# A change to a kernel

A Trainium2 kernel in raw Bass. Each change is traced through the code before it is run; then its result is given, and at the end why.

## The inputs

From the reference program:

~~~python
kernel_name = 'mk_adj_resnorm_d2_adj_r2_9432c3'
~~~

The reference program's inputs, by name, type and shape:

~~~text
x: float32 [5120, 64]
adj: float32 [5120, 5120]
L0_gnn_W_u: float32 [64, 64]
L0_gnn_diag_u: float32 [2048]
L0_gnn_par_u: float32 [2]
L0_gnn_W_i: float32 [64, 64]
L0_gnn_diag_i: float32 [3072]
L0_gnn_par_i: float32 [2]
L0_gnn_ln_gamma: float32 [64]
L0_gnn_ln_beta: float32 [64]
L1_gnn_W: float32 [64, 64]
L1_gnn_b: float32 [64]
~~~

## The kernel

This version passes the check below. Parts that the changes do not touch are left out, as marked.

~~~python
import concourse.bass as bass
from concourse import mybir
from contextlib import ExitStack
N = 5120
F = 64
P = 128
NB = N // P
JW = 512
JB = JW // P
NJ = N // JW
CB = 4
NQ = NB // CB
GB = 8
NG = NB // GB
RES = 2
USERS = 2048 // P
HS = NG * JB
Q32 = 32
NS = 9
UNITS = 2
UQ = 4
SPARE = NB // CB * RES - NS
T_GROUPS = 7
ACT_MOVES = [(a, c) for a in range(4) for c in range(4) if (a + c) % 2]
POOL_MOVES = [(a, c) for a in range(4) for c in range(4) if (a + c) % 2 == 0]
ACT_COPIES = [(a, d) for a in range(4) for d in range(1, 4) if (a + d) % 2]
DVE_COPIES = [(a, d) for a in range(4) for d in range(1, 4) if (a + d) % 2 == 0]
EPS = 1e-5
FIRST_CUTS = ([0, 1, 2, 3, 4, 5], [6, 7, 8, 9])
CUTS = ([0, 1, 2, 3, 8, 9], [4, 5, 6, 7])
WARM = 4
def build(nc, x, adj, W_u, diag_u, par_u, W_i, diag_i, par_i, gamma, beta, W1, b1, out):
    f32 = mybir.dt.float32
    bf16 = mybir.dt.bfloat16
    ALU = mybir.AluOpType
    ACT = mybir.ActivationFunctionType
    AX = mybir.AxisListType.X
    x_rows = x.rearrange("(b p) f -> p b f", p=P)
    out_rows = out.rearrange("(b p) f -> p b f", p=P)
    adj_rows = adj.rearrange("(b p) j -> p b j", p=P)
    ctx = ExitStack()
    with ctx:
        def sb(name, shape, dt=f32):
            return ctx.enter_context(nc.sbuf_tensor(name, shape, dt))
        def sem(name):
            return ctx.enter_context(nc.semaphore(name))
# ... lines 47 to 50 left out
        WB = CB // RES
        X = sb("X", [P, NB, F])
        E = sb("E", [P, NB, F])
        T = [sb(f"T{i}", [P, JB, 4, F]) for i in range(2)]
        before = T[1][:, :, :, :].rearrange("p b d f -> p (b d f)")
        after = T[0][:, :, :, :].rearrange("p b d f -> p (b d f)")
        zeros = before[:, 0:256].bitcast(bf16)
        WM = before[:, 256:256 + 3 * P].rearrange("p (w n) -> p w n", n=P)
        diag = before[0:NB, 640:640 + P]
        W_out = sb("W_out", [P, P])
        Y = [after[:, i * GB * F:(i + 1) * GB * F].rearrange("p (b f) -> p b f", f=F) for i in range(2)]
# ... lines 62 to 66 left out
        spare = [v.rearrange("p (b j) -> p b j", b=CB) for v in eighths]
        turn = [sb(f"turn{i}", [P, JW]) for i in range(2)]
        C = sb("C", [P, GB, F])
# ... lines 70 to 73 left out
        ident = sb("ident", [P, P])
        centre = sb("centre", [P, P])
        pairs = sb("pairs", [P, 2])
        gamma_col = sb("gamma_col", [P, 1])
# ... lines 78 to 81 left out
        beta_b = sb("beta_b", [P, F])
        bias_b = sb("bias_b", [P, F])
# ... lines 84 to 87 left out
        dinv = sb("dinv", [P, NB])
        mask = scale
        rsum = sb("rsum", [P, GB])
        var = sb("var", [P, GB])
        std = sb("std", [P, GB])
# ... lines 93 to 98 left out
        psum = ctx.enter_context(nc.psum_tensor("psum", [P, 8, 512], f32))
        bank = [psum[:, i, :] for i in range(8)]
        acc = psum[:, 0:4, :]
        half = [slice(0, F), slice(F, 2 * F)]
# ... lines 103 to 106 left out
        o_turn = [bank[4 + i][:, 0:JB * F].rearrange("p (b f) -> p b f", f=F) for i in range(2)]
# ... lines 108 to 111 left out
        x_loaded = [sem(f"x_loaded{g}") for g in range(NG)]
        consts_loaded = sem("consts_loaded")
        scales_loaded = sem("scales_loaded")
        weights_loaded = [sem(f"weights_loaded{i}") for i in range(3)]
# ... lines 116 to 123 left out
        spare_loaded = [sem(f"spare_loaded{i}") for i in range(SPARE)]
        chunk_summed = sem("chunk_summed")
        chunk_cut = sem("chunk_cut")
        moved_act = sem("moved_act")
        moved_pool = sem("moved_pool")
        unit_used = sem("unit_used")
        turned_used = sem("turned_used")
        chunk_swept = sem("chunk_swept")
        out_stored = [sem(f"out_stored{i}") for i in range(2)]
        pool_chain = sem("pool_chain")
        weights_zeroed = sem("weights_zeroed")
# ... lines 135 to 151 left out
        h_done = sem("h_done")
# ... lines 153 to 155 left out
        hh_ready = sem("hh_ready")
# ... lines 157 to 162 left out
        std_h_ready = sem("std_h_ready")
        std_y_ready = sem("std_y_ready")
# ... lines 165 to 170 left out
        oT_ready = sem("oT_ready")
        o_turned = sem("o_turned")
        o_read = sem("o_read")
# ... lines 174 to 179 left out
        finish_chain = sem("finish_chain")
        def feat(v, n=GB):
            return v[:, :].unsqueeze(1).to_broadcast([P, n, F])
        def rows(v, n=GB, f=F):
            return v.unsqueeze(2).to_broadcast([P, n, f])
        def chunk(step, q):
            return slot[(step * NQ + q) % NS]
        def loads_before(i):
            return len(range(i, NJ * NQ, NS))
        def cuts_by(c):
            first, then = FIRST_CUTS if c < NQ else CUTS
            return c // NQ * NQ + (first + then).index(c % NQ) + 1
        def cuts_of(step, qs):
            return max(cuts_by(step * NQ + q) for q in qs)
        def resident(s, q):
            m = q + 1 if s == 0 else q
            if s == 0 or q == 0:
                return spare[m], spare_loaded[m], 1
            i = ((NJ - RES + s) * NQ + q) % NS
            return slot[i][:, :, :], slot_loaded[i], loads_before(i)
        pair = [resident(m % RES, m // RES)[0].rearrange("p b j -> p (b j)").rearrange("p (b j) -> p b j", b=WB)
                for m in range(RES * NQ)]
        block = ctx.enter_context(nc.Block())
        @block.sync
        def _(sp):
            def load(view, landed, q, J):
                sp.dma_start(view, adj_rows[:, q * CB:(q + 1) * CB, J * JW:(J + 1) * JW]).then_inc(landed, 16)
            sp.dma_start(diag[0:USERS, :], diag_u.rearrange("(b p) -> b p", p=P)).then_inc(scales_loaded, 16)
            sp.dma_start(diag[USERS:NB, :], diag_i.rearrange("(b p) -> b p", p=P)).then_inc(scales_loaded, 16)
            sp.dma_start(par[:, 0:2], par_u.unsqueeze(0).to_broadcast([P, 2])).then_inc(scales_loaded, 16)
            sp.dma_start(par[:, 2:4], par_i.unsqueeze(0).to_broadcast([P, 2])).then_inc(scales_loaded, 16)
            for c in range(NJ * NQ):
                if c >= NS:
                    n = c - NS
                    if n % NQ == NQ - 1:
                        sp.wait_ge(t_done, n // NQ + 1)
                    else:
                        sp.wait_ge(chunk_summed, n // NQ * (NQ - 1) + n % NQ + 1)
                    sp.wait_ge(chunk_cut, cuts_by(n))
                load(slot[c % NS][:, :, :], slot_loaded[c % NS], c % NQ, (c // NQ + RES) % NJ)
            for m in range(SPARE):
                if m == 0:
                    sp.wait_ge(moved_act, NJ * len(ACT_MOVES))
                    sp.wait_ge(moved_pool, NJ * len(POOL_MOVES))
                elif m in (2, 5):
                    sp.wait_ge(h_done, 1 if m == 2 else 2)
                elif m == 9:
                    sp.wait_ge(h_done, 3)
                load(spare[m], spare_loaded[m], max(m - 1, 0), 1 if m == 0 else 0)
            for k in range(1, NJ // RES):
                for m in range(RES * NQ):
                    s, q = m % RES, m // RES
                    if k == 1 and q == NQ - 1:
                        sp.wait_ge(acc_done, s + 1)
                    elif k == 1:
                        sp.wait_ge(chunk_swept, m + 1)
                    else:
                        sp.wait_ge(chunk_swept, RES * (NQ - 1) + (k - 2) * RES * NQ + m + 1)
                    sp.dma_start(pair[m], adj_rows[:, m * WB:(m + 1) * WB, k * RES * JW:(k + 1) * RES * JW])\
                      .then_inc(resident(s, q)[1], 16)
        @block.gpsimd
        def _(pool):
            chain = [0]
            def link(ins):
                chain[0] += 1
                ins.then_inc(pool_chain, 1)
                pool.wait_ge(pool_chain, chain[0])
            def put(v, value, pattern, base):
                return nc.gpsimd.affine_select(out=v, in_=v, compare_op=ALU.not_equal, fill=value,
                                               base=base, pattern=pattern, channel_multiplier=1)
            for w in (WM[:, 0, :], WM[:, 2, :], W_out[:, :]):
                nc.gpsimd.memset(w, 0.0).then_inc(weights_zeroed, 1)
            link(nc.gpsimd.memset(ident[:, :], 0.0))
            put(ident[:, :], 1.0, [[-1, P]], 0).then_inc(ident_ready, 1)
            nc.gpsimd.memset(zeros, 0.0).then_inc(zeros_ready, 1)
            link(nc.gpsimd.memset(WM[:, 1, :], 0.0))
            for h in half:
                link(nc.gpsimd.memset(WM[h, 1, h], -1.0 / F))
            put(WM[:, 1, :], 1.0 - 1.0 / F, [[-1, P]], 0).then_inc(centre_ready, 1)
            nc.gpsimd.memset(eps_col[:, :], EPS).then_inc(eps_ready, 1)
            nc.gpsimd.memset(E[:, :, F - 1:F], 1.0).then_inc(ones_ready, 1)
            pool.wait_ge(centre_ready, 1)
            nc.gpsimd.tensor_copy(centre[:, :], WM[:, 1, :]).then_inc(centre_ready, 1)
            link(nc.gpsimd.memset(pairs[:, :], 0.0))
            for i, h in enumerate(half):
                nc.gpsimd.memset(pairs[h, i:i + 1], 1.0).then_inc(pairs_ready, 1)
                pool.wait_ge(pairs_ready, i + 1)
            link(nc.gpsimd.memset(fold[:, :], 0.0))
            link(put(fold[:, :], 1.0, [[-1, F]], 0))
            put(fold[:, :], 1.0, [[-1, F]], -F).then_inc(fold_ready, 1)
            link(nc.gpsimd.memset(fold_t[:, :], 0.0))
            link(nc.gpsimd.memset(fold_t[:, F - 1:F], -1.0))
            for h in range(2):
                link(put(fold_t[:, 0:F - 1], 1.0, [[-1, F - 1]], -h * F))
                link(put(fold_t[:, F - 1:F], 0.0, [[0, 1]], -(h * F + F - 1)))
                put(fold_t[:, F:F + 1], 1.0, [[0, 1]], -(h * F + F - 1)).then_inc(fold_ready, 1)
                pool.wait_ge(fold_ready, 2 + h)
            pool.wait_ge(consts_loaded, 16 * 4)
            for g in range(NG):
                pool.wait_ge(e_ready, g + 1)
                Xg = X[:, g * GB:(g + 1) * GB, :]
                link(nc.gpsimd.tensor_scalar(Xg, Xg, 2.0, None, ALU.mult))
                nc.gpsimd.tensor_tensor(Xg, Xg, feat(beta_b), ALU.add).then_inc(residual_ready, 1)
            pool.wait_ge(residual_ready, NG)
            moves = 0
            for step in range(NJ):
                pool.wait_ge(chunk_cut, cuts_of(step, (8, 9)))
                if step >= 1:
                    pool.wait_ge(turned_used, step)
                for a, c in POOL_MOVES:
                    nc.gpsimd.tensor_copy(turned[c * Q32:(c + 1) * Q32, a, :, :],
                                          cut_last[a * Q32:(a + 1) * Q32, c, :, :]).then_inc(moved_pool, 1)
                    moves += 1
                    pool.wait_ge(moved_pool, moves)
            for g in range(NG):
                Xg = X[:, g * GB:(g + 1) * GB, :]
                pool.wait_ge(rstd_ready, g + 1)
                nc.gpsimd.tensor_tensor(Xg, Xg, rows(rstd_y[:, g, :]), ALU.mult).then_inc(x1_ready, 1)
                pool.wait_ge(x1_ready, g + 1)
        @block.scalar
        def _(act):
            def load_x(g):
                act.dma_start(X[:, g * GB:(g + 1) * GB, :], x_rows[:, g * GB:(g + 1) * GB, :])\
                   .then_inc(x_loaded[g], 16)
            def load_w(i, to, w):
                for r in half:
                    act.dma_start(to[r, r], w).then_inc(weights_loaded[i], 16)
            load_x(0)
            act.wait_ge(weights_zeroed, 3)
            load_w(0, WM[:, 0, :], W_u)
            load_x(1)
            load_w(1, WM[:, 2, :], W_i)
            for g in range(2, NG):
                load_x(g)
            for v, d in ((beta_b, beta), (bias_b, b1)):
                act.dma_start(v[:, :], d.unsqueeze(0).to_broadcast([P, F])).then_inc(consts_loaded, 16)
            for h in half:
                act.dma_start(gamma_col[h, :], gamma.rearrange("(f o) -> f o", o=1)).then_inc(consts_loaded, 16)
            load_w(2, W_out, W1)
            act.wait_ge(eps_ready, 1)
            nc.scalar.activation(std_h[0][:, 0:1], eps_col[:, :], ACT.Sqrt)
            for g in range(NG):
# ... lines 322 to 325 left out
            def spread_T(step):
                act.wait_ge(t_ready, 2 * step + 1)
                for a, d in ACT_COPIES:
                    c = (a + d) % 4
                    nc.scalar.activation(T[step % 2][a * Q32:(a + 1) * Q32, :, d, :],
                                         T[step % 2][c * Q32:(c + 1) * Q32, :, 0, :], ACT.Copy).then_inc(spread_act, 1)
            def move(step):
                act.wait_ge(chunk_cut, cuts_of(step, (8, 9)))
                if step >= 1:
                    act.wait_ge(turned_used, step)
                for a, c in ACT_MOVES:
                    nc.scalar.activation(turned[c * Q32:(c + 1) * Q32, a, :, :],
                                         cut_last[a * Q32:(a + 1) * Q32, c, :, :], ACT.Copy).then_inc(moved_act, 1)
# ... lines 339 to 344 left out
            def h_sums(g):
                if g < NG - 1:
                    return acc[:, :, g * P:(g + 1) * P].rearrange("p a (k r) -> p a k r", r=Q32)
                return bank[4].rearrange("p (a k r) -> p a k r", k=CB, r=Q32)
            def copy_hT(g):
                act.wait_ge(h_done, 2 if g < NG - 1 else 3)
                if g == NG - 1:
                    act.wait_ge(h_turned, 1)
                nc.scalar.activation(hT[g].rearrange("p (k a r) -> p a k r", k=CB, r=Q32), h_sums(g),
                                     ACT.Copy).then_inc(hT_ready, 1)
            def square_h(g):
                if g == NG - 1:
                    act.wait_ge(h_summed, 1)
                nc.scalar.activation(hh[g].rearrange("p (k a r) -> p a k r", k=CB, r=Q32), h_sums(g),
                                     ACT.Square).then_inc(hh_ready, 1)
            def root_h(g):
                act.wait_ge(h_summed, g + 1)
                if g >= 2:
                    act.wait_ge(h_read, g - 1)
                nc.scalar.activation(std_h[g % 2][:, :], sums[:, 0, :], ACT.Sqrt, bias=eps_col[:, 0:1],
                                     scale=1.0 / F).then_inc(std_h_ready, 1)
            def copy_yT(g):
                act.wait_ge(y_turned, g + 1)
                if g >= 1:
                    act.wait_ge(y_summed, g)
                else:
                    act.wait_ge(h_summed, 2)
                nc.scalar.activation(yy, y_turn, ACT.Square).then_inc(yy_ready, 1)
                if g >= 1:
                    act.wait_ge(yw_done, g)
                nc.scalar.activation(xT[1], y_turn, ACT.Copy).then_inc(yT_ready, 1)
            def root_y(g):
                act.wait_ge(y_summed, g + 1)
                if g >= 2:
                    act.wait_ge(rstd_ready, g - 1)
                nc.scalar.activation(std_y[g % 2][:, :], sums[:, 1, :], ACT.Sqrt, bias=eps_col[:, 0:1],
                                     scale=1.0 / F).then_inc(std_y_ready, 1)
            copy_hT(0)
            square_h(0)
            copy_hT(1)
            square_h(1)
            root_h(0)
            for g in (2, 3):
                copy_hT(g)
                square_h(g)
            root_h(1)
            copy_yT(0)
            root_y(0)
            copy_yT(1)
            copy_hT(4)
            square_h(4)
            for g in range(2, NG):
                root_h(g)
                root_y(g - 1)
                copy_yT(g)
            root_y(NG - 1)
            def copy_oT(J):
                if J < RES:
                    act.wait_ge(acc_done, J + 1)
                    act.wait_ge(h_turned, NG)
                else:
                    act.wait_ge(chunk_swept, RES * (NQ - 1) + J // RES * RES * NQ)
                    act.wait_ge(o_turned, J - RES + 1)
                nc.scalar.activation(turn[J % RES][:, :], bank[J % 4][:, :], ACT.Copy).then_inc(oT_ready, 1)
            def finish(J):
                par_ = J % RES
                act.wait_ge(o_centred, J + 1)
                nc.scalar.activation(Y[0][:, JB:2 * JB, :], Y[0][:, 0:JB, :], ACT.Square).then_inc(o_squared, 1)
                act.wait_ge(o_var, J + 1)
                nc.scalar.activation(std[:, 0:JB], var[:, 0:JB], ACT.Sqrt).then_inc(o_root, 1)
                act.wait_ge(out_ready, J + 1)
                act.dma_start(out_rows[:, J * JB:(J + 1) * JB, :], Y[1][:, par_ * JB:(par_ + 1) * JB, :])\
                   .then_inc(out_stored[par_], 16)
            for k in range(NJ // RES):
                for s in range(RES):
                    copy_oT(k * RES + s)
                for s in range(RES):
                    finish(k * RES + s)
            for i in range(2):
                act.wait_ge(out_stored[i], 16 * (NJ // 2))
        @block.vector
        def _(dve):
            chain = [0]
            def link(ins):
                chain[0] += 1
                ins.then_inc(dve_chain, 1)
                dve.wait_ge(dve_chain, chain[0])
# ... lines 432 to 459 left out
            def copy_tT(step):
                dve.wait_ge(t_done, step + 1)
                v.tensor_copy(turn[0][:, :], t_acc[:, :]).then_inc(tT_ready, 1)
            def copy_t(step, i):
                dve.wait_ge(t_turned, step + 1)
                v.tensor_copy(T[i][:, :, 0, :], t_turn[:, :, 0:F]).then_inc(t_ready, 1)
                v.tensor_copy(deg[:, step * JB:(step + 1) * JB], t_turn[:, :, F]).then_inc(t_ready, 1)
                dve.wait_ge(t_ready, 2 * step + 1)
                for a, d in DVE_COPIES:
                    c = (a + d) % 4
                    v.tensor_copy(T[i][a * Q32:(a + 1) * Q32, :, d, :],
                                  T[i][c * Q32:(c + 1) * Q32, :, 0, :]).then_inc(spread_dve, 1)
# ... lines 472 to 487 left out
            def sum_degrees():
                dve.wait_ge(t_ready, 2 * NJ)
                late = RES * JB
                link(v.tensor_scalar(mask[:, late:NB], deg[:, 0:NB - late], 1.0, None, ALU.add))
                link(v.tensor_scalar(mask[:, 0:late], deg[:, NB - late:NB], 1.0, None, ALU.add))
                v.tensor_scalar(dinv[:, :], mask[:, :], 1.2e-38, None, ALU.max).then_inc(dinv_sum, 1)
            def centre_residual(g):
                Xg = X[:, g * GB:(g + 1) * GB, :]
                dve.wait_ge(residual_ready, g + 1)
                link(v.tensor_reduce(rsum[:, :], Xg, AX, ALU.add))
                v.scalar_tensor_tensor(Xg, rows(rsum[:, :]), -1.0 / F, Xg, ALU.mult, ALU.add)\
                 .then_inc(residual_centred, 1)
# ... lines 500 to 521 left out
            def norm_h(g):
                Xg = X[:, g * GB:(g + 1) * GB, :]
                dve.wait_ge(std_h_ready, g + 1)
                link(v.reciprocal(rstd_h[:, :], std_h[g % 2][:, :]))
                dve.wait_ge(h_turned, g + 1)
                if g >= 1:
                    dve.wait_ge(y_ready, g)
                v.tensor_tensor(C[:, :, :], h_turn[g % 2], rows(rstd_h[:, :]), ALU.mult).then_inc(h_read, 1)
                dve.wait_ge(h_read, g + 1)
                v.tensor_tensor(Xg, C[:, :, :], Xg, ALU.add).then_inc(y_ready, 1)
            def norm_y(g):
                dve.wait_ge(std_y_ready, g + 1)
                v.reciprocal(rstd_y[:, g, :], std_y[g % 2][:, :]).then_inc(rstd_ready, 1)
                dve.wait_ge(rstd_ready, g + 1)
                if g >= 1:
                    dve.wait_ge(z_ready, g)
                link(v.tensor_tensor(z_scale[:, :], rstd_y[:, g, :], dinv[:, g * GB:(g + 1) * GB], ALU.mult))
            def make_z(g):
                dve.wait_ge(yw_done, g + 1)
                v.tensor_tensor(E[:, g * GB:(g + 1) * GB, :], yw, rows(z_scale[:, :]), ALU.mult).then_inc(z_ready, 1)
            norm_h(0)
            norm_h(1)
            for g in range(NG):
                norm_y(g)
                make_z(g)
                if g + 2 < NG:
                    norm_h(g + 2)
            def finish(J):
                i = J % RES
                o, sq, r = Y[0][:, 0:JB, :], Y[0][:, JB:2 * JB, :], rstd[:, 0:JB]
                stage = Y[1][:, i * JB:(i + 1) * JB, :]
                blocks = slice(J * JB, (J + 1) * JB)
                def after(n, ins):
                    ins.then_inc(finish_chain, 1)
                    dve.wait_ge(finish_chain, J * 6 + n)
                dve.wait_ge(o_turned, J + 1)
                if J == 0:
                    dve.wait_ge(x1_ready, NG)
                if J >= 1:
                    dve.wait_ge(out_ready, J)
                v.tensor_tensor(o, o_turn[i], E[:, blocks, :], ALU.add).then_inc(o_read, 1)
                dve.wait_ge(o_read, J + 1)
                after(1, v.tensor_tensor(o, o, rows(dinv[:, blocks], JB), ALU.mult))
                after(2, v.tensor_tensor(o, o, feat(bias_b, JB), ALU.add))
                after(3, v.scalar_tensor_tensor(o, o, 0.0, X[:, blocks, :], ALU.max, ALU.add))
                after(4, v.tensor_reduce(rsum[:, 0:JB], o, AX, ALU.add))
                v.scalar_tensor_tensor(o, rows(rsum[:, 0:JB], JB), -1.0 / F, o, ALU.mult, ALU.add)\
                 .then_inc(o_centred, 1)
                dve.wait_ge(o_squared, J + 1)
                after(5, v.tensor_reduce(rsum[:, 0:JB], sq, AX, ALU.add))
                v.tensor_scalar(var[:, 0:JB], rsum[:, 0:JB], 1.0 / F, EPS, ALU.mult, ALU.add).then_inc(o_var, 1)
                dve.wait_ge(o_root, J + 1)
                after(6, v.reciprocal(r, std[:, 0:JB]))
                if J >= RES:
                    dve.wait_ge(out_stored[i], J // RES * 16)
                v.tensor_tensor(stage, o, rows(r, JB), ALU.mult).then_inc(out_ready, 1)
            for J in range(NJ):
                finish(J)
        @block.tensor
        def _(pe):
            mm = nc.tensor.matmul
            def transpose_rows(to, g):
                for i in range(GB // 2):
                    b = g * GB + 2 * i
                    last = nc.tensor.transpose(to[:, i * P:(i + 1) * P],
                                               X[:, b:b + 2, :].rearrange("p b f -> p (b f)"), ident[:, :])
                return last
            def turn_x(g):
                pe.wait_ge(x_loaded[g], 16)
                if g >= 2:
                    pe.wait_ge(xT_ready, g - 1)
                transpose_rows(x_turn[g % 2], g).then_inc(xT_done, 1)
# ... lines 594 to 607 left out
            def sweep(acc, view, b):
                return mm(acc[half[b % 2], :], E[:, b, :], view[:, b % CB, :], start=(b < 2), stop=(b >= NB - 2))
            def first_sums(q):
                pe.wait_ge(e_ready, q * CB // GB + 1)
                pe.wait_ge(slot_loaded[q % NS], (q // NS + 1) * 16)
                for b in range(q * CB, (q + 1) * CB):
                    last = sweep(t_acc, chunk(0, q), b)
                last.then_inc(chunk_summed if q < NQ - 1 else t_done, 1)
# ... lines 616 to 641 left out
            def turn_t(step):
                pe.wait_ge(tT_ready, step + 1)
                for jb in range(JB):
                    last = mm(t_turn[:, jb, :], turn[0][:, jb * P:(jb + 1) * P], fold_t[:, :], start=True, stop=True)
                last.then_inc(t_turned, 1)
            turn_t(0)
            def turn_h(g):
                pe.wait_ge(hT_ready, g + 1)
                if g == 0:
                    pe.wait_ge(gamma_ready, 1)
                if g >= 2:
                    pe.wait_ge(h_read, g - 1)
                for k in range(CB):
                    last = mm(bank[5 + g % 2].rearrange("p (h k f) -> p k h f", h=2, f=F)[:, k],
                              hT[g][:, k * P:(k + 1) * P], centre[:, :], start=True, stop=True)
                last.then_inc(h_turned, 1)
            def sum_h(g):
                pe.wait_ge(hh_ready, g + 1)
                if g == 0:
                    pe.wait_ge(pairs_ready, 2)
                elif g == 1:
                    pe.wait_ge(std_h_ready, 1)
                else:
                    pe.wait_ge(std_y_ready, g - 1)
                for k in range(CB):
                    last = mm(sums[:, 0, :].rearrange("p (h k) -> p k h", k=CB)[:, k], hh[g][:, k * P:(k + 1) * P],
                              pairs[:, :], start=True, stop=True)
                last.then_inc(h_summed, 1)
            def t_pairs(step, lo, hi):
                for p in range(lo, hi):
                    q = p // 2
                    if p % 2 == 0:
                        c = step * NQ + q
                        pe.wait_ge(slot_loaded[c % NS], (c // NS + 1) * 16)
                    for b in (2 * p, 2 * p + 1):
                        last = sweep(t_acc, chunk(step, q), b)
                    if p == HS - 1:
                        last.then_inc(t_done, 1)
                    elif p % 2 == 1:
                        last.then_inc(chunk_summed, 1)
            def h_group(step, u, jb):
                for c in range(4):
                    for a in range(4):
                        rows_a = slice(a * Q32, (a + 1) * Q32)
                        for h in range(2):
                            last = mm(acc[half[h], a, u * 2 * P:(u + 1) * 2 * P], T[step % 2][rows_a, jb, (c - a) % 4, :],
                                      cut[u][rows_a, c, h, :, jb * P:(jb + 1) * P],
                                      start=False, stop=False, skip_group_check=True)
                return last
            def h_last(step, jb):
                for h in range(2):
                    last = mm(bank[4][half[h], :], T[step % 2][:, jb, 0, :], turned[:, :, h, jb * P:(jb + 1) * P],
                              start=False, stop=False, skip_group_check=True)
                return last
            def h_step(step):
                final = step == NJ - 1
                for n in range(UNITS * JB):
                    u, jb = n // JB, n % JB
                    if not final and n < T_GROUPS:
                        t_pairs(step + 1, n * HS // T_GROUPS, (n + 1) * HS // T_GROUPS)
                    if n == 0:
                        pe.wait_ge(t_ready, step * 2 + 2)
                        pe.wait_ge(spread_act, (step + 1) * len(ACT_COPIES))
                        pe.wait_ge(spread_dve, (step + 1) * len(DVE_COPIES))
                    if jb == 0:
                        pe.wait_ge(chunk_cut, cuts_of(step, range(u * UQ, (u + 1) * UQ)))
                    last = h_group(step, u, jb)
                    if jb == JB - 1:
                        last.then_inc(unit_used if not final else h_done, 1)
                if not final:
                    turn_t(step + 1)
                    pe.wait_ge(moved_act, (step + 1) * len(ACT_MOVES))
                    pe.wait_ge(moved_pool, (step + 1) * len(POOL_MOVES))
                    for jb in range(JB):
                        last = h_last(step, jb)
                    last.then_inc(turned_used, 1)
            for step in range(NJ):
                h_step(step)
            def turn_y(g):
                pe.wait_ge(y_ready, g + 1)
                if g == 0:
                    pe.wait_ge(hT_ready, NG - 1)
                    pe.wait_ge(hh_ready, NG - 1)
                else:
                    pe.wait_ge(yT_ready, g)
                transpose_rows(y_turn, g).then_inc(y_turned, 1)
            def sum_y(g):
                pe.wait_ge(yy_ready, g + 1)
                if g == 0:
                    pe.wait_ge(std_h_ready, 2)
                else:
                    pe.wait_ge(std_h_ready, g + 2 if g < NG - 1 else NG)
                    pe.wait_ge(std_y_ready, g)
                for i in range(GB // 2):
                    last = mm(sums[:, 1, 2 * i:2 * i + 2], yy[:, i * P:(i + 1) * P], pairs[:, :], start=True, stop=True)
                last.then_inc(y_summed, 1)
            def project_y(g):
                pe.wait_ge(yT_ready, g + 1)
                if g == 0:
                    pe.wait_ge(weights_loaded[2], 16 * 2)
                else:
                    pe.wait_ge(z_ready, g)
                for i in range(GB // 2):
                    last = mm(bank[2][:, i * P:(i + 1) * P], xT[1][:, i * P:(i + 1) * P], W_out[:, :],
                              start=True, stop=True)
                last.then_inc(yw_done, 1)
            def out_sweep(s, q):
                view, landed, loads = resident(s, q)
                pe.wait_ge(landed, loads * 16)
                for b in range(q * CB, (q + 1) * CB):
                    last = sweep(bank[s], view, b)
                last.then_inc(chunk_swept if q < NQ - 1 else acc_done, 1)
            def pair_sweep(k, m):
                landed, loads = resident(m % RES, m // RES)[1:]
                pe.wait_ge(landed, (loads + k) * 16)
                for s in range(RES):
                    for b in range(m * WB, (m + 1) * WB):
                        last = mm(bank[(k * RES + s) % 4][half[b % 2], :], E[:, b, :],
                                  pair[m][:, b % WB, s * JW:(s + 1) * JW], start=(b < 2), stop=(b >= NB - 2))
                last.then_inc(chunk_swept, 1)
            def turn_o(J):
                pe.wait_ge(oT_ready, J + 1)
                if J >= RES:
                    pe.wait_ge(o_read, J - RES + 1)
                for jb in range(JB):
                    last = mm(o_turn[J % RES][:, jb, :], turn[J % RES][:, jb * P:(jb + 1) * P], fold[:, :],
                              start=True, stop=True)
                last.then_inc(o_turned, 1)
            def first_round(q):
                pe.wait_ge(z_ready, q * CB // GB + 1)
                for s in range(RES):
                    out_sweep(s, q)
            def last_products(jbs):
                for jb in jbs:
                    last = h_last(NJ - 1, jb)
                return last
            turn_h(0)
            sum_h(0)
            turn_h(1)
            sum_h(1)
            pe.wait_ge(moved_act, NJ * len(ACT_MOVES))
            pe.wait_ge(moved_pool, NJ * len(POOL_MOVES))
            last_products((0, 1))
            turn_y(0)
            last_products((2, 3)).then_inc(h_done, 1)
            sum_y(0)
            project_y(0)
            turn_y(1)
            first_round(0)
            turn_h(2)
            sum_h(2)
            sum_y(1)
            project_y(1)
            first_round(1)
            turn_y(2)
            turn_h(3)
            sum_h(3)
            first_round(2)
            sum_y(2)
            project_y(2)
            first_round(3)
            turn_y(3)
            turn_h(4)
            sum_h(4)
            first_round(4)
            sum_y(3)
            project_y(3)
            first_round(5)
# ... lines 810 to 815 left out
            for k in range(1, NJ // RES):
                if k >= 2:
                    pe.wait_ge(oT_ready, (k - 1) * RES)
                for m in range(RES * NQ):
                    pair_sweep(k, m)
                    if m == 1:
                        for s in range(RES):
                            turn_o((k - 1) * RES + s)
            for s in range(RES):
                turn_o(NJ - RES + s)
_INS = ['x', 'adj', 'L0_gnn_W_u', 'L0_gnn_diag_u', 'L0_gnn_par_u', 'L0_gnn_W_i', 'L0_gnn_diag_i',
        'L0_gnn_par_i', 'L0_gnn_ln_gamma', 'L0_gnn_ln_beta', 'L1_gnn_W', 'L1_gnn_b']
def kernel(**inputs):
    import numpy as _np
    import concourse.bacc as _bacc
    from concourse import mybir as _mybir
    from concourse.bass_utils import run_bass_kernel_spmd as _run
    nc = _bacc.Bacc("TRN2", target_bir_lowering=False, num_devices=1)
    arrays, args = {}, []
    for name in _INS:
        a = _np.ascontiguousarray(inputs[name])
        arrays[f"in_{name}_dram"] = a
        args.append(nc.dram_tensor(f"in_{name}_dram", a.shape, _mybir.dt.from_np(a.dtype), kind="ExternalInput").ap())
    args.append(nc.dram_tensor("out_dram", (N, F), _mybir.dt.float32, kind="ExternalOutput").ap())
    build(nc, *args)
    r = _run(nc, [arrays], core_ids=[0])
    return r.results[0]["out_dram"]
~~~

## The check

Each version is built for the chip and then run in the instruction-level simulator with its race detector on. The run must end, and the outputs must be finite and agree with the reference within bounds. A version can fail by a data race, a semaphore race, a deadlock, NaN or inf, wrong values, a read of memory that it has not written, or a refusal by the build. The simulator fills memory that was never written with NaN and refuses most reads of bytes that still belong to an earlier tile.

## Change 1, to the kernel above

~~~diff
--- before.py
+++ after.py
@@ -20,7 +20,7 @@
 UNITS = 2
 UQ = 4
 SPARE = NB // CB * RES - NS
-T_GROUPS = 7
+T_ROUNDS = 4
 ACT_MOVES = [(a, c) for a in range(4) for c in range(4) if (a + c) % 2]
 POOL_MOVES = [(a, c) for a in range(4) for c in range(4) if (a + c) % 2 == 0]
 ACT_COPIES = [(a, d) for a in range(4) for d in range(1, 4) if (a + d) % 2]
@@ -29,6 +29,8 @@
 FIRST_CUTS = ([0, 1, 2, 3, 4, 5], [6, 7, 8, 9])
 CUTS = ([0, 1, 2, 3, 8, 9], [4, 5, 6, 7])
 WARM = 4
+LATE = 6
+TAIL = (NJ // RES - 1, RES * NQ - 4)
 def build(nc, x, adj, W_u, diag_u, par_u, W_i, diag_i, par_i, gamma, beta, W1, b1, out):
     f32 = mybir.dt.float32
     bf16 = mybir.dt.bfloat16
@@ -199,15 +201,23 @@
             return slot[i][:, :, :], slot_loaded[i], loads_before(i)
         pair = [resident(m % RES, m // RES)[0].rearrange("p b j -> p (b j)").rearrange("p (b j) -> p b j", b=WB)
                 for m in range(RES * NQ)]
+        def tail_part(m):
+            i = m - TAIL[1]
+            return NQ - 2 + i % 2, NJ - RES + i // 2
         block = ctx.enter_context(nc.Block())
         @block.sync
         def _(sp):
             def load(view, landed, q, J):
                 sp.dma_start(view, adj_rows[:, q * CB:(q + 1) * CB, J * JW:(J + 1) * JW]).then_inc(landed, 16)
+            def load_x(g):
+                sp.dma_start(X[:, g * GB:(g + 1) * GB, :], x_rows[:, g * GB:(g + 1) * GB, :])\
+                  .then_inc(x_loaded[g], 16)
+            load_x(0)
             sp.dma_start(diag[0:USERS, :], diag_u.rearrange("(b p) -> b p", p=P)).then_inc(scales_loaded, 16)
             sp.dma_start(diag[USERS:NB, :], diag_i.rearrange("(b p) -> b p", p=P)).then_inc(scales_loaded, 16)
             sp.dma_start(par[:, 0:2], par_u.unsqueeze(0).to_broadcast([P, 2])).then_inc(scales_loaded, 16)
             sp.dma_start(par[:, 2:4], par_i.unsqueeze(0).to_broadcast([P, 2])).then_inc(scales_loaded, 16)
+            load_x(1)
             for c in range(NJ * NQ):
                 if c >= NS:
                     n = c - NS
@@ -217,26 +227,43 @@
                         sp.wait_ge(chunk_summed, n // NQ * (NQ - 1) + n % NQ + 1)
                     sp.wait_ge(chunk_cut, cuts_by(n))
                 load(slot[c % NS][:, :, :], slot_loaded[c % NS], c % NQ, (c // NQ + RES) % NJ)
-            for m in range(SPARE):
+                if c + 2 < NG:
+                    load_x(c + 2)
+                if c == NS - 1:
+                    sp.wait_ge(weights_zeroed, 3)
+                    for v, d in ((beta_b, beta), (bias_b, b1)):
+                        sp.dma_start(v[:, :], d.unsqueeze(0).to_broadcast([P, F])).then_inc(consts_loaded, 16)
+                    for h in half:
+                        sp.dma_start(gamma_col[h, :], gamma.rearrange("(f o) -> f o", o=1)).then_inc(consts_loaded, 16)
+                        sp.dma_start(W_out[h, h], W1).then_inc(weights_loaded[2], 16)
+            def load_spare(m):
+                load(spare[m], spare_loaded[m], max(m - 1, 0), 1 if m == 0 else 0)
+            for m in range(SPARE - 2):
                 if m == 0:
                     sp.wait_ge(moved_act, NJ * len(ACT_MOVES))
                     sp.wait_ge(moved_pool, NJ * len(POOL_MOVES))
                 elif m in (2, 5):
                     sp.wait_ge(h_done, 1 if m == 2 else 2)
-                elif m == 9:
-                    sp.wait_ge(h_done, 3)
-                load(spare[m], spare_loaded[m], max(m - 1, 0), 1 if m == 0 else 0)
+                load_spare(m)
             for k in range(1, NJ // RES):
                 for m in range(RES * NQ):
                     s, q = m % RES, m // RES
+                    if k == 1 and m == LATE:
+                        sp.wait_ge(h_done, 3)
+                        load_spare(SPARE - 2)
+                        load_spare(SPARE - 1)
                     if k == 1 and q == NQ - 1:
                         sp.wait_ge(acc_done, s + 1)
                     elif k == 1:
                         sp.wait_ge(chunk_swept, m + 1)
                     else:
                         sp.wait_ge(chunk_swept, RES * (NQ - 1) + (k - 2) * RES * NQ + m + 1)
-                    sp.dma_start(pair[m], adj_rows[:, m * WB:(m + 1) * WB, k * RES * JW:(k + 1) * RES * JW])\
-                      .then_inc(resident(s, q)[1], 16)
+                    view, landed, _ = resident(s, q)
+                    if (k, m) >= TAIL:
+                        load(view, landed, *tail_part(m))
+                    else:
+                        sp.dma_start(pair[m], adj_rows[:, m * WB:(m + 1) * WB, k * RES * JW:(k + 1) * RES * JW])\
+                          .then_inc(landed, 16)
         @block.gpsimd
         def _(pool):
             chain = [0]
@@ -298,24 +325,12 @@
                 pool.wait_ge(x1_ready, g + 1)
         @block.scalar
         def _(act):
-            def load_x(g):
-                act.dma_start(X[:, g * GB:(g + 1) * GB, :], x_rows[:, g * GB:(g + 1) * GB, :])\
-                   .then_inc(x_loaded[g], 16)
             def load_w(i, to, w):
                 for r in half:
                     act.dma_start(to[r, r], w).then_inc(weights_loaded[i], 16)
-            load_x(0)
             act.wait_ge(weights_zeroed, 3)
             load_w(0, WM[:, 0, :], W_u)
-            load_x(1)
             load_w(1, WM[:, 2, :], W_i)
-            for g in range(2, NG):
-                load_x(g)
-            for v, d in ((beta_b, beta), (bias_b, b1)):
-                act.dma_start(v[:, :], d.unsqueeze(0).to_broadcast([P, F])).then_inc(consts_loaded, 16)
-            for h in half:
-                act.dma_start(gamma_col[h, :], gamma.rearrange("(f o) -> f o", o=1)).then_inc(consts_loaded, 16)
-            load_w(2, W_out, W1)
             act.wait_ge(eps_ready, 1)
             nc.scalar.activation(std_h[0][:, 0:1], eps_col[:, :], ACT.Sqrt)
             for g in range(NG):
@@ -353,6 +368,7 @@
                 nc.scalar.activation(hT[g].rearrange("p (k a r) -> p a k r", k=CB, r=Q32), h_sums(g),
                                      ACT.Copy).then_inc(hT_ready, 1)
             def square_h(g):
+                act.wait_ge(h_done, 2 if g < NG - 1 else 3)
                 if g == NG - 1:
                     act.wait_ge(h_summed, 1)
                 nc.scalar.activation(hh[g].rearrange("p (k a r) -> p a k r", k=CB, r=Q32), h_sums(g),
@@ -379,11 +395,11 @@
                     act.wait_ge(rstd_ready, g - 1)
                 nc.scalar.activation(std_y[g % 2][:, :], sums[:, 1, :], ACT.Sqrt, bias=eps_col[:, 0:1],
                                      scale=1.0 / F).then_inc(std_y_ready, 1)
+            square_h(0)
             copy_hT(0)
-            square_h(0)
             copy_hT(1)
+            root_h(0)
             square_h(1)
-            root_h(0)
             for g in (2, 3):
                 copy_hT(g)
                 square_h(g)
@@ -391,19 +407,24 @@
             copy_yT(0)
             root_y(0)
             copy_yT(1)
+            root_y(1)
+            root_h(2)
             copy_hT(4)
             square_h(4)
-            for g in range(2, NG):
-                root_h(g)
-                root_y(g - 1)
-                copy_yT(g)
-            root_y(NG - 1)
+            copy_yT(2)
+            root_y(2)
+            root_h(3)
+            copy_yT(3)
+            root_h(4)
+            root_y(3)
+            copy_yT(4)
+            root_y(4)
             def copy_oT(J):
                 if J < RES:
                     act.wait_ge(acc_done, J + 1)
                     act.wait_ge(h_turned, NG)
                 else:
-                    act.wait_ge(chunk_swept, RES * (NQ - 1) + J // RES * RES * NQ)
+                    act.wait_ge(chunk_swept, RES * (NQ - 1) + J // RES * RES * NQ - (2 if J == NJ - RES else 0))
                     act.wait_ge(o_turned, J - RES + 1)
                 nc.scalar.activation(turn[J % RES][:, :], bank[J % 4][:, :], ACT.Copy).then_inc(oT_ready, 1)
             def finish(J):
@@ -415,11 +436,14 @@
                 act.wait_ge(out_ready, J + 1)
                 act.dma_start(out_rows[:, J * JB:(J + 1) * JB, :], Y[1][:, par_ * JB:(par_ + 1) * JB, :])\
                    .then_inc(out_stored[par_], 16)
-            for k in range(NJ // RES):
+            for k in range(NJ // RES - 1):
                 for s in range(RES):
                     copy_oT(k * RES + s)
                 for s in range(RES):
                     finish(k * RES + s)
+            for J in range(NJ - RES, NJ):
+                copy_oT(J)
+                finish(J)
             for i in range(2):
                 act.wait_ge(out_stored[i], 16 * (NJ // 2))
         @block.vector
@@ -539,13 +563,19 @@
             def make_z(g):
                 dve.wait_ge(yw_done, g + 1)
                 v.tensor_tensor(E[:, g * GB:(g + 1) * GB, :], yw, rows(z_scale[:, :]), ALU.mult).then_inc(z_ready, 1)
+            def make_group(g):
+                norm_y(g)
+                make_z(g)
             norm_h(0)
             norm_h(1)
-            for g in range(NG):
-                norm_y(g)
-                make_z(g)
-                if g + 2 < NG:
-                    norm_h(g + 2)
+            make_group(0)
+            make_group(1)
+            norm_h(2)
+            make_group(2)
+            norm_h(3)
+            norm_h(4)
+            make_group(3)
+            make_group(4)
             def finish(J):
                 i = J % RES
                 o, sq, r = Y[0][:, 0:JB, :], Y[0][:, JB:2 * JB, :], rstd[:, 0:JB]
@@ -553,25 +583,24 @@
                 blocks = slice(J * JB, (J + 1) * JB)
                 def after(n, ins):
                     ins.then_inc(finish_chain, 1)
-                    dve.wait_ge(finish_chain, J * 6 + n)
+                    dve.wait_ge(finish_chain, J * 5 + n)
                 dve.wait_ge(o_turned, J + 1)
                 if J == 0:
                     dve.wait_ge(x1_ready, NG)
                 if J >= 1:
                     dve.wait_ge(out_ready, J)
-                v.tensor_tensor(o, o_turn[i], E[:, blocks, :], ALU.add).then_inc(o_read, 1)
+                v.tensor_tensor(o, o_turn[i], rows(dinv[:, blocks], JB), ALU.mult).then_inc(o_read, 1)
                 dve.wait_ge(o_read, J + 1)
-                after(1, v.tensor_tensor(o, o, rows(dinv[:, blocks], JB), ALU.mult))
-                after(2, v.tensor_tensor(o, o, feat(bias_b, JB), ALU.add))
-                after(3, v.scalar_tensor_tensor(o, o, 0.0, X[:, blocks, :], ALU.max, ALU.add))
-                after(4, v.tensor_reduce(rsum[:, 0:JB], o, AX, ALU.add))
+                after(1, v.tensor_tensor(o, o, feat(bias_b, JB), ALU.add))
+                after(2, v.scalar_tensor_tensor(o, o, 0.0, X[:, blocks, :], ALU.max, ALU.add))
+                after(3, v.tensor_reduce(rsum[:, 0:JB], o, AX, ALU.add))
                 v.scalar_tensor_tensor(o, rows(rsum[:, 0:JB], JB), -1.0 / F, o, ALU.mult, ALU.add)\
                  .then_inc(o_centred, 1)
                 dve.wait_ge(o_squared, J + 1)
-                after(5, v.tensor_reduce(rsum[:, 0:JB], sq, AX, ALU.add))
+                after(4, v.tensor_reduce(rsum[:, 0:JB], sq, AX, ALU.add))
                 v.tensor_scalar(var[:, 0:JB], rsum[:, 0:JB], 1.0 / F, EPS, ALU.mult, ALU.add).then_inc(o_var, 1)
                 dve.wait_ge(o_root, J + 1)
-                after(6, v.reciprocal(r, std[:, 0:JB]))
+                after(5, v.reciprocal(r, std[:, 0:JB]))
                 if J >= RES:
                     dve.wait_ge(out_stored[i], J // RES * 16)
                 v.tensor_tensor(stage, o, rows(r, JB), ALU.mult).then_inc(out_ready, 1)
@@ -655,18 +684,20 @@
                     last = mm(bank[5 + g % 2].rearrange("p (h k f) -> p k h f", h=2, f=F)[:, k],
                               hT[g][:, k * P:(k + 1) * P], centre[:, :], start=True, stop=True)
                 last.then_inc(h_turned, 1)
+            read = {"h": 0, "y": 0, "last": "h"}
+            def wait_sums_read():
+                pe.wait_ge(std_h_ready if read["last"] == "h" else std_y_ready, read[read["last"]])
             def sum_h(g):
                 pe.wait_ge(hh_ready, g + 1)
                 if g == 0:
                     pe.wait_ge(pairs_ready, 2)
-                elif g == 1:
-                    pe.wait_ge(std_h_ready, 1)
                 else:
-                    pe.wait_ge(std_y_ready, g - 1)
+                    wait_sums_read()
                 for k in range(CB):
                     last = mm(sums[:, 0, :].rearrange("p (h k) -> p k h", k=CB)[:, k], hh[g][:, k * P:(k + 1) * P],
                               pairs[:, :], start=True, stop=True)
                 last.then_inc(h_summed, 1)
+                read.update(h=g + 1, last="h")
             def t_pairs(step, lo, hi):
                 for p in range(lo, hi):
                     q = p // 2
@@ -695,18 +726,19 @@
                 return last
             def h_step(step):
                 final = step == NJ - 1
-                for n in range(UNITS * JB):
-                    u, jb = n // JB, n % JB
-                    if not final and n < T_GROUPS:
-                        t_pairs(step + 1, n * HS // T_GROUPS, (n + 1) * HS // T_GROUPS)
+                for n in range(T_ROUNDS):
+                    u, jb = n * UNITS // T_ROUNDS, n * UNITS * JB // T_ROUNDS % JB
+                    if not final:
+                        t_pairs(step + 1, n * HS // T_ROUNDS, (n + 1) * HS // T_ROUNDS)
                     if n == 0:
                         pe.wait_ge(t_ready, step * 2 + 2)
                         pe.wait_ge(spread_act, (step + 1) * len(ACT_COPIES))
                         pe.wait_ge(spread_dve, (step + 1) * len(DVE_COPIES))
                     if jb == 0:
                         pe.wait_ge(chunk_cut, cuts_of(step, range(u * UQ, (u + 1) * UQ)))
-                    last = h_group(step, u, jb)
-                    if jb == JB - 1:
+                    for i in range(UNITS * JB // T_ROUNDS):
+                        last = h_group(step, u, jb + i)
+                    if jb + i == JB - 1:
                         last.then_inc(unit_used if not final else h_done, 1)
                 if not final:
                     turn_t(step + 1)
@@ -727,14 +759,11 @@
                 transpose_rows(y_turn, g).then_inc(y_turned, 1)
             def sum_y(g):
                 pe.wait_ge(yy_ready, g + 1)
-                if g == 0:
-                    pe.wait_ge(std_h_ready, 2)
-                else:
-                    pe.wait_ge(std_h_ready, g + 2 if g < NG - 1 else NG)
-                    pe.wait_ge(std_y_ready, g)
+                wait_sums_read()
                 for i in range(GB // 2):
                     last = mm(sums[:, 1, 2 * i:2 * i + 2], yy[:, i * P:(i + 1) * P], pairs[:, :], start=True, stop=True)
                 last.then_inc(y_summed, 1)
+                read.update(y=g + 1, last="y")
             def project_y(g):
                 pe.wait_ge(yT_ready, g + 1)
                 if g == 0:
@@ -759,13 +788,21 @@
                         last = mm(bank[(k * RES + s) % 4][half[b % 2], :], E[:, b, :],
                                   pair[m][:, b % WB, s * JW:(s + 1) * JW], start=(b < 2), stop=(b >= NB - 2))
                 last.then_inc(chunk_swept, 1)
+            def tail_sweep(m):
+                view, landed, loads = resident(m % RES, m // RES)
+                q, J = tail_part(m)
+                pe.wait_ge(landed, (loads + NJ // RES - 1) * 16)
+                for b in range(q * CB, (q + 1) * CB):
+                    last = sweep(bank[J % 4], view, b)
+                last.then_inc(chunk_swept, 1)
             def turn_o(J):
-                pe.wait_ge(oT_ready, J + 1)
                 if J >= RES:
                     pe.wait_ge(o_read, J - RES + 1)
+                mm(bank[4 + J % RES][:, 0:JB * F], ident[:, :], E[:, J * JB:(J + 1) * JB, :], start=True, stop=True)
+                pe.wait_ge(oT_ready, J + 1)
                 for jb in range(JB):
                     last = mm(o_turn[J % RES][:, jb, :], turn[J % RES][:, jb * P:(jb + 1) * P], fold[:, :],
-                              start=True, stop=True)
+                              start=False, stop=True, skip_group_check=True)
                 last.then_inc(o_turned, 1)
             def first_round(q):
                 pe.wait_ge(z_ready, q * CB // GB + 1)
@@ -775,35 +812,34 @@
                 for jb in jbs:
                     last = h_last(NJ - 1, jb)
                 return last
+            sum_h(0)
             turn_h(0)
-            sum_h(0)
             turn_h(1)
             sum_h(1)
-            pe.wait_ge(moved_act, NJ * len(ACT_MOVES))
-            pe.wait_ge(moved_pool, NJ * len(POOL_MOVES))
-            last_products((0, 1))
             turn_y(0)
-            last_products((2, 3)).then_inc(h_done, 1)
             sum_y(0)
             project_y(0)
             turn_y(1)
             first_round(0)
-            turn_h(2)
-            sum_h(2)
             sum_y(1)
             project_y(1)
             first_round(1)
+            turn_h(2)
+            sum_h(2)
+            first_round(2)
+            pe.wait_ge(moved_act, NJ * len(ACT_MOVES))
+            pe.wait_ge(moved_pool, NJ * len(POOL_MOVES))
+            last_products(range(JB)).then_inc(h_done, 1)
             turn_y(2)
+            first_round(3)
+            sum_y(2)
+            project_y(2)
             turn_h(3)
             sum_h(3)
-            first_round(2)
-            sum_y(2)
-            project_y(2)
-            first_round(3)
+            first_round(4)
             turn_y(3)
             turn_h(4)
             sum_h(4)
-            first_round(4)
             sum_y(3)
             project_y(3)
             first_round(5)
@@ -817,12 +853,16 @@
                 if k >= 2:
                     pe.wait_ge(oT_ready, (k - 1) * RES)
                 for m in range(RES * NQ):
-                    pair_sweep(k, m)
+                    if (k, m) < TAIL:
+                        pair_sweep(k, m)
+                    else:
+                        tail_sweep(m)
                     if m == 1:
                         for s in range(RES):
                             turn_o((k - 1) * RES + s)
-            for s in range(RES):
-                turn_o(NJ - RES + s)
+                    if (k, m) == (TAIL[0], TAIL[1] + 1):
+                        turn_o(NJ - RES)
+            turn_o(NJ - 1)
 _INS = ['x', 'adj', 'L0_gnn_W_u', 'L0_gnn_diag_u', 'L0_gnn_par_u', 'L0_gnn_W_i', 'L0_gnn_diag_i',
         'L0_gnn_par_i', 'L0_gnn_ln_gamma', 'L0_gnn_ln_beta', 'L1_gnn_W', 'L1_gnn_b']
 def kernel(**inputs):
~~~

### Trace

1. Hunks in diff order.
 - `T_GROUPS = 7` becomes `T_ROUNDS = 4`; `LATE = 6` and `TAIL = (4, 16)` are new.
 - `tail_part` is new. Sync now issues the x loads, the constants and `W_out` (`x_loaded`, `consts_loaded`, `weights_loaded[2]`).
 - Spares 9 and 10 load inside the k=1 loop. The last four k=4 loads become whole chunks.
 - Scalar loses those loads; `square_h` gains an `h_done` wait; the roots and copies are reordered.
 - `copy_oT(8)` waits for 2 fewer `chunk_swept`; the last two columns are finished one at a time.
 - Vector: `norm_h`/`make_group` order, and a `finish` chain of 5 without the E addition.
 - Tensor: `wait_sums_read`, `h_step` rounds, `tail_sweep`, an identity matmul in `turn_o` (banks 4, 5), and a later `last_products`.

2. Sync prologue. NG=5, so x groups 0 and 1 go before the chunk loop and c=0,1,2 load groups 2,3,4, each once. At c=8, `sp.wait_ge(weights_zeroed, 3)` needs only three Pool memsets at the head of their queue. `consts_loaded` then gets 2+2 DMAs, matching `16 * 4`, and `weights_loaded[2]` gets 2, matching `16 * 2`. This all precedes the first blocking wait at c=9, which needs `chunk_summed` 1. The printed path to it (x, e_ready, slot 0) has its loads issued by then. The inner `h` selects `W_out[h, h]`, the same diagonal blocks as before. No cycle appears.

3. `h_step`. For n=0..3, u is 0,0,1,1 and jb is 0,2,0,2; `t_pairs` covers 0-4, 5-9, 10-14, 15-19. Each round runs two groups, so `jb + i == 3` at n=1 and n=3: two increments, as before. Does the coarser interleave starve the slot loads? Chunk (step+1, q) reuses the slot of (step, q+1). Round 1 reaches q=4, needing cut 5 before `unit_used` of u=0; the old n=3 reached pair 10 (q=5, cut 6) before that same increment. Round 0 reaches q=2, needing cuts 1 to 3, which belong to the first list. Round 3 reaches q=9, needing (step+1, 0) cut after `unit_used` of u=0; the old n=6 needed the same before u=1 ended. The body of `cut_chunk` is left out, but no new demand precedes an increment that the old order already required ahead of it, except round 0's first-list cuts. Those depend on earlier steps' units.

4. Semaphore cycle in the normalisation section. Tensor order: sum_h0, turn_h0, turn_h1, sum_h1, turn_y0, sum_y0, project0, turn_y1, round0, sum_y1. Scalar: square0, hT0, hT1, root_h0 (`h_summed` 1), square1, hT2, square2, hT3, square3, root_h1, yT0, root_y0, yT1, root_y1, root_h2, hT4.
 - turn_y0 needs `hT_ready` 4 and `hh_ready` 4; on the way Scalar needs only `h_summed` 1, from sum_h0. Clear.
 - sum_h2 waits `std_y_ready` 2, from root_y1, which needs `y_summed` 2. Already issued.
 - copy_hT4 needs `h_done` 3. `last_products` stands after round 2, whose `z_ready` 2 comes from `make_group(1)`. That needs `std_y_ready` 2, ahead of copy_hT4 on Scalar. Clear.
 - turn_y2 needs `y_ready` 3: norm_h(2) needs root_h2, also ahead of copy_hT4.
 - sum_y2, turn_h3, sum_h3 (`std_y_ready` 3), round4 (`z_ready` 3), turn_y3 (`y_ready` 4 via root_h3), sum_h4 (`std_h_ready` 4), sum_y3 (`std_h_ready` 5 via root_h4) each meet a producer already released. Vector's norm_h(4) before make_group(3) needs `std_h_ready` 5, from root_h4, ahead of root_y3.
 The group-4 calls after round 5 are left out.

5. The sums bank. Could a Tensor write meet a Scalar read there? `read` is updated at each sum; the next sum waits for the root of the last one. Roots on Scalar come in order h0,h1,y0,y1,h2,y2,h3,h4,y3,y4, and the sums in the same order. Closed. The buffers `std_h[g % 2]` and `std_y[g % 2]` keep `h_read` and `rstd_ready` waits.

6. Moving `last_products` later. It reads T[1] and `turned`, and writes bank 4. Its operands must survive rounds 0 to 2. Spares 9 and 10 still wait `h_done` 3; the new k=1 loads m=0..5 reuse only chunks already swept (spares 0 to 3 and slots). copy_hT4 and square_h4 read bank 4 only at `h_done` 3. The placement of yy and xT is left out; old copy_yT(0) could already overlap products 2 and 3.

7. LATE. m=0..5 need `chunk_swept` 6, given by rounds 0 to 2, before `last_products`. Then `h_done` 3 and the two loads. Round 8 needs spare 9 and round 9 spare 10; sync gets there without waiting for either round. No circular wait.

8. Tail. m=16..19 give (q,J) = (8,8),(9,8),(8,9),(9,9): rows 32 to 39 of both columns, exactly the replaced pairs' area. Load waits are 58+m+1 at k=4, after the k=3 sweep of that buffer. The landing count is loads+4, as four reloads have been made. J%4 is banks 0 and 1, matching (8+s)%4. `copy_oT(8)` waits 18+80-2 = 96, reached after m=17; bank 0 is then complete while bank 1 continues. `turn_o(8)` needs `oT_ready` 9, which Scalar reaches after finish(7), fed by turn_o(7) at m=1. Scalar's finish(8) needs only `o_turned` 9, then copy_oT(9) needs 98. Order is consistent.

9. `turn_o`'s new matmul, before `oT_ready`. Does anyone still read banks 4 or 5? Bank 4: turn_h4 and sum_h4 already made Tensor wait `hT_ready` 5 and `hh_ready` 5. Bank 5: group 4 of h is read by norm_h(4), before `y_ready` 5 and `z_ready` 5, needed before the final rounds. For J>=2, `o_read` J-1 stands in front. Operands: ident [128,128] and E [128,4,64], 256 columns, fp32, one bank; a 2-D output with 3-D moving data already occurs in `h_group`.

10. Accumulation. The identity write with start=True clears the bank's bits and sets columns 0-255; the Trainium skill's PSUM page says later writes without it add where bits are set. The four fold matmuls cover 64 columns each on all 128 partitions, so each adds E once. Vector then drops its E addition and multiplies by dinv: the same value, with one PSUM input.

11. `finish` on Vector: five `after` calls, `J * 5 + n`, counts 1..5 then 6..10. `o_read` is still waited before the in-place work. `out_ready` and `out_stored` guards remain.

12. Weighing. Every printed count closes. The riskiest new access is the early identity matmul into bank 4 or 5, closed by `pe.wait_ge(hh_ready, g + 1)` for g=4, the y_ready wait, and `pe.wait_ge(o_read, J - RES + 1)`. What remains uncertain is hidden buffer aliasing. The forecast is a pass.

Verdict before the run: it passes the check (chance of passing: 83 in 100).

### Result

The version passed the check. It also gave the right result on a Trainium2 chip.

## Why change 1 passed

A near version failed with a data race:

~~~text
PsumBankConflict: PSUM bank conflict (core 0): Activation READ(psum) and the earlier PE WRITE(psum) both use PSUM bank 0, partitions 0-31, and nothing orders them: the earlier instruction is PE instruction #2875 and engine Activation is only synchronized with PE instructions through #2866.
Prior Instruction I-4960 :  PE Matmult out=[dt.float32@psum_set:[[4096, 64], [1, 256]]] in=[dt.float32@cut0_set+2048:[[8192, 32], [512, 2], [1, 128]], dt.float32@T1_set+64:[[1024, 32], [1, 64]]] start_tensor_calc=False stop_tensor_calc=False tile_size=(32, 64) tile_position=(0, 0) 
[cut]
~~~

From that version to this one:

~~~diff
--- before.py
+++ after.py
@@ -369,4 +369,5 @@
                                      ACT.Copy).then_inc(hT_ready, 1)
             def square_h(g):
+                act.wait_ge(h_done, 2 if g < NG - 1 else 3)
                 if g == NG - 1:
                     act.wait_ge(h_summed, 1)
@@ -798,9 +799,9 @@
                 if J >= RES:
                     pe.wait_ge(o_read, J - RES + 1)
-                mm(bank[4 + J % RES][:, 0:JB * F], ident[:, :], E[:, J * JB:(J + 1) * JB, :], start=True, stop=False)
+                mm(bank[4 + J % RES][:, 0:JB * F], ident[:, :], E[:, J * JB:(J + 1) * JB, :], start=True, stop=True)
                 pe.wait_ge(oT_ready, J + 1)
                 for jb in range(JB):
                     last = mm(o_turn[J % RES][:, jb, :], turn[J % RES][:, jb * P:(jb + 1) * P], fold[:, :],
-                              start=False, stop=jb == JB - 1, skip_group_check=True)
+                              start=False, stop=True, skip_group_check=True)
                 last.then_inc(o_turned, 1)
             def first_round(q):
~~~

The change puts `square_h(0)` ahead of `copy_hT(0)` on Scalar. `square_h(0)` reads `acc[:, :, 0:P]`, columns 0 to 127 of banks 0 to 3. Tensor's `h_group` accumulates into those banks until the final step's second `h_done` increment. The old order needed no wait inside `square_h`, because `copy_hT(0)` ran first and waited for `h_done` 2. In the new order, the added `act.wait_ge(h_done, 2 if g < NG - 1 else 3)` takes over that protection. The value 2 is needed because u=1 writes columns 256 to 511 of the same banks.

The near version lacked only this wait, apart from its `stop` flags. Its message shows an Activation read against PE instruction #2875 in bank 0, with operands `cut0` and `T1`: a 256-column `h_group` product of u=0 in an odd step, likely step 9. Activation was synchronized with PE only through #2866. The message as shown does not name the reading instruction. It is `square_h(0)`: the added wait stands in `square_h` and removed the fault, and the next instruction on Scalar, `copy_hT(0)`, already waited for `h_done` 2. The `stop` edits do not order engines.

The deciding rule comes from the message and from the Trainium skill's PSUM page: two engines may not touch one bank and quadrant unordered, even at disjoint columns.

The trace in hindsight. The forecast was right, but the deciding place was not tested. Step 1 notes that `square_h` gains an `h_done` wait, and step 6 uses it for group 4's read of bank 4, yet no step asks what orders the read of banks 0 to 3 by `square_h(0)`, which now comes first. Step 4 is false where it says "on the way Scalar needs only `h_summed` 1": `square_h` and `copy_hT` also wait for `h_done` 2. Step 12 ranks the identity matmul as riskiest; the near run failed at an Activation read of bank 0 instead. The other counts hold on recount: 20 pairs in four rounds, 96 and 98 for `copy_oT`, loads+4 in the tail. Steps 3, 6 and 9 lean partly on left-out lines (`cut_chunk`, buffer placement, the later rounds); the passing run and the chip result settle those doubts for this version.

To carry over. When a change reorders two readers of PSUM banks on one engine, check that whichever now comes first carries the wait that the earlier leader supplied, with a count that covers every writer of those banks, not only of the columns read.
